# A change to a kernel

A Trainium2 kernel in Tile for eight cores. Each change is traced through the code before it is run; then its result is given, and at the end why.

## The inputs

From the reference program:

~~~python
kernel_name = 'mk_audio_tower_d1_tok_audfeat2048_r4_898000'
~~~

The reference program's inputs, by name, type and shape, before any split over the cores:

~~~text
x: bfloat16 [64, 750, 1]
L0_tok_W: bfloat16 [512, 128]
L0_tok_b: bfloat16 [512]
L0_attn_Wq: bfloat16 [512, 2048]
L0_attn_bq: bfloat16 [2048]
L0_attn_Wk: bfloat16 [512, 2048]
L0_attn_bk: bfloat16 [2048]
L0_attn_Wv: bfloat16 [512, 2048]
L0_attn_bv: bfloat16 [2048]
L0_attn_Wo: bfloat16 [2048, 512]
L0_attn_bo: bfloat16 [512]
L0_ffn_gate_w: bfloat16 [2816, 512]
L0_ffn_down_w: bfloat16 [512, 1408]
L0_ffn_gate_norm_w: bfloat16 [512]
L0_ffn_down_norm_w: bfloat16 [1408]
~~~

## The kernel

This version passes the check below.

~~~python
import concourse.bass as bass
from concourse import mybir
BF = mybir.dt.bfloat16
F16 = mybir.dt.float16
F32 = mybir.dt.float32
ALU = mybir.AluOpType
ACT = mybir.ActivationFunctionType
AX = mybir.AxisListType
AXES = ("core_a", "core_b", "hbm")
NB = 8
T = 10
D = 512
H = 16
INTER = 1408
GC = 352
DC = 64
NEG = -1.0e30
SCALE = 1.0 / (128.0 ** 0.5)
M16 = 1536.0
EPS = 1e-5
def input_shard_spec():
    return {
        "x": (AXES, None, None),
        "L0_attn_Wq": (None, AXES),
        "L0_attn_Wk": (None, AXES),
        "L0_attn_Wv": (None, AXES),
        "L0_attn_bv": (AXES,),
        "L0_attn_Wo": (AXES, None),
        "L0_ffn_gate_w": (AXES, None),
        "L0_ffn_down_w": (AXES, None),
    }
def kernel(tc, ins, outs):
    nc = tc.nc
    ET = mybir.EngineType
    with (
        tc.sbuf_pool(name="sb", bufs=1) as sb,
        tc.psum_pool(name="pf", bufs=1) as pf,
        tc.psum_pool(name="ps", bufs=4) as ps,
        tc.manual_schedule(engines={ET.PE, ET.Activation, ET.DVE, ET.Pool, ET.SP}),
    ):
        body(tc, nc, ins, outs, sb, pf, ps)
def body(tc, nc, ins, outs, sb, pf, ps):
    vec, act, pe, pool = nc.vector, nc.scalar, nc.tensor, nc.gpsimd
    out = outs[0].rearrange("b t d -> (b t) d")
    def bank(shape, dt=F32):
        return ps.tile(shape, dt, name="bank", tag="bank")
    def tile(shape, dt, name):
        return sb.tile(shape, dt, name=name)
    def row(name):
        return ins[name].rearrange("(o n) -> o n", o=1)
    def mm(o, lhsT, rhs, start, stop=True):
        pe.matmul(o, lhsT, rhs, start=start, stop=stop, skip_group_check=True)
    x8 = tile([NB, 750], BF, "x8")
    W = tile([128, 4, 129], BF, "W")
    brow = tile([1, 512], BF, "brow")
    wq = tile([128, 4, 256], BF, "wq")
    wk = tile([128, 4, 256], BF, "wk")
    gw = tile([88, 4, 512], BF, "gw")
    dw = tile([64, INTER], BF, "dw")
    wv = tile([128, 4, 256], BF, "wv")
    wo = tile([128, 2, 512], BF, "wo")
    cbq = tile([128, 8, 256], BF, "cbq")
    cbk = tile([128, 8, 256], BF, "cbk")
    cv4 = tile([128, 2, 4], BF, "cv4")
    nc.vector.memset(cv4[:], 0.0)
    borow = tile([1, 512], BF, "borow")
    g1 = tile([96, 512], BF, "g1")
    g2 = tile([96, INTER], BF, "g2")
    ld = nc.sync.dma_start
    ld(out=W[:, :, 0:128], in_=ins["L0_tok_W"].rearrange("(c d) p -> d c p", d=128))
    ld(out=W[:, :, 128:129], in_=ins["L0_tok_b"].rearrange("(c d o) -> d c o", d=128, o=1))
    ld(out=x8[:], in_=ins["x"].rearrange("b s o -> b (s o)"))
    ld(out=wq[:], in_=ins["L0_attn_Wq"].rearrange("(c d) n -> d c n", d=128))
    ld(out=brow[:], in_=row("L0_tok_b"))
    ld(out=gw[:], in_=ins["L0_ffn_gate_w"].rearrange("(r p) k -> p r k", p=88))
    ld(out=wk[:], in_=ins["L0_attn_Wk"].rearrange("(c d) n -> d c n", d=128))
    ld(out=wv[:], in_=ins["L0_attn_Wv"].rearrange("(c d) n -> d c n", d=128))
    ld(out=cv4[:].rearrange("p h j -> p (h j)")[:, 1:8:6], in_=ins["L0_attn_bv"].rearrange("(h d) -> d h", d=128))
    ld(out=borow[:], in_=row("L0_attn_bo"))
    act.preload_act_table(ACT.Exp)
    fillsrc = tile([128, 512], BF, "fillsrc")
    vec.memset(fillsrc[:], 0.0)
    mean_w = tile([128, 128], BF, "mean_w")
    vec.memset(mean_w[:], 1.0 / 512.0)
    ones = tile([1, 128], BF, "ones")
    vec.memset(ones[:], 1.0)
    ones32 = tile([128, 128], F32, "ones32")
    vec.memset(ones32[:], 1.0)
    wsum = tile([128, 3], F32, "wsum")
    vec.memset(wsum[:], 0.0)
    PT96 = tile([128, 3, 32], BF, "PT96")
    vec.memset(PT96[:], 0.0)
    PT80 = tile([128, 96], BF, "PT80")
    vec.memset(PT80[:], 0.0)
    st2 = tile([96, 2], F32, "st2")
    vec.memset(st2[:], 1.0)
    m16 = tile([128, 1], F32, "m16")
    vec.memset(m16[:], M16)
    nm16 = tile([128, 1], F32, "nm16")
    vec.memset(nm16[:], -M16)
    UT = [tile([128, 4, 96], BF, "UT%d" % i) for i in range(4)]
    for u in UT:
        vec.memset(u[:, :, 90:96], 0.0)
    wT = tile([32, 96], BF, "wT")
    vec.memset(wT[:, 90:96], 0.0)
    R2 = tile([128, 90], BF, "R2")
    st2b = tile([96, 4, 32], BF, "st2b")
    vec.memset(st2b[:], 0.0)
    irep = tile([96, 32], F32, "irep")
    Pblk = tile([96, 3, 128], BF, "Pblk")
    vec.memset(Pblk[:], 0.0)
    ident = tile([128, 128], BF, "ident")
    pool.memset(ident[:], 1.0)
    pool.affine_select(out=ident[:], in_=ident[:], pattern=[[-1, 128]], compare_op=ALU.is_equal,
                       fill=0.0, base=0, channel_multiplier=1)
    dTp = pf.tile([128, 11, DC], BF, name="dTp")
    LB = [pf.tile([128, 512], F32, name="LB%d" % i) for i in range(2)]
    L = [b[0:96, 0:256].rearrange("p (h t) -> p h t", h=8) for b in LB]
    h2f = pf.tile([128, 512], F32, name="h2")
    h2 = h2f[0:96, :]
    H = [h2f[0:96, 0:256], LB[0][0:96, 256:512]]
    def warm(b, n):
        for _ in range(n):
            mm(b[0:96, 0:256], mean_w[:, 0:96], fillsrc[:, 0:256], True)
    Mq = tile([128, 256], BF, "Mq")
    Mk = tile([128, 256], BF, "Mk")
    cqrow = tile([128, 256], BF, "cqrow")
    ckrow = tile([128, 256], BF, "ckrow")
    Mqall = tile([128, 8, 256], BF, "Mqall")
    Mkall = tile([128, 8, 256], BF, "Mkall")
    wsgall = tile([128, 8, 2], F32, "wsgall")
    wsdall = tile([128, 8, 1], F32, "wsdall")
    Mvo = [tile([128, 512], BF, "Mvo%d" % i) for i in range(2)]
    Mvoall = [tile([128, 8, n], BF, "Mvoall%d" % i) for i, n in enumerate((512, 256, 256))]
    E4 = tile([4, 512], BF, "E4")
    Eall = tile([32, 512], BF, "Eall")
    gT = [tile([128, 4, 176], BF, "gT%d" % i) for i in range(2)]
    gall = [tile([128, 8, 4, 176], BF, "gall%d" % i) for i in range(2)]
    dT = tile([128, 11, DC], BF, "dT")
    dall = tile([128, 8, 11, DC], BF, "dall")
    fin = [tile([80, 256], BF, "fin%d" % i) for i in range(2)]
    finall = [tile([80, 8, 256], BF, "finall%d" % i) for i in range(2)]
    shared = [Mqall[:], Mkall[:], cbq[0:97:32], cbk[0:97:32], wsgall[:], wsdall[:], Mvoall[0][:], Mvoall[1][:], Mvoall[2][:], Eall[:],
              gall[0][:], gall[1][:], dall[:], finall[0][:], finall[1][:]]
    with tc.collective(replica_groups=[list(range(8))], shared_outs=shared, sems=len(shared)) as cc:
        used = []
        def gather(dst, src, pat="R p f -> S p R f"):
            i = len(used)
            used.append(i)
            inc = cc.remote_dma_broadcast_einops(dst, src, remote_sem=cc.sems[i], repeat=pat)
            return lambda: cc.wait_inc(cc.sems[i], inc, acquire=[dst])
        ld(out=cbq[1:98:32], in_=ins["L0_attn_bq"].rearrange("(o r n) -> o r n", o=1, r=8).to_broadcast([4, 8, 256]))
        ld(out=cbk[1:98:32], in_=ins["L0_attn_bk"].rearrange("(o r n) -> o r n", o=1, r=8).to_broadcast([4, 8, 256]))
        phalf = tile([128, 1], F32, "phalf")
        pool.memset(phalf[:], 0.5)
        mhalf = tile([128, 1], F32, "mhalf")
        pool.memset(mhalf[:], -0.5)
        mone = tile([128, 1], F32, "mone")
        pool.memset(mone[:], -1.0)
        w32 = tile([96, 8, 2, 2], BF, "w32")
        pool.memset(w32[:], 1.0)
        ident16 = tile([128, 128], F16, "ident16")
        pool.tensor_copy(ident16[:], ident[:])
        repl = tile([32, 3, 32], BF, "repl")
        pool.tensor_copy(repl[:], ident[0:32, 0:32].unsqueeze(1).to_broadcast([32, 3, 32]))
        mask0 = tile([32, 32], BF, "mask0")
        pool.memset(mask0[:], NEG)
        for k in range(T):
            pool.affine_select(out=mask0[:], in_=mask0[:], pattern=[[-1, 32]], compare_op=ALU.not_equal,
                               fill=0.0, base=-3 * k, channel_multiplier=1)
        maskh = tile([32, 8, 32], BF, "maskh")
        pool.tensor_copy(maskh[:], mask0[:].unsqueeze(1).to_broadcast([32, 8, 32]))
        bones = tile([96, 3, 32], BF, "bones")
        pool.memset(bones[:], 1.0)
        pool.affine_select(out=bones[:], in_=bones[:], pattern=[[-32, 3], [0, 32]], compare_op=ALU.is_ge,
                           fill=0.0, base=0, channel_multiplier=1)
        pool.affine_select(out=bones[:], in_=bones[:], pattern=[[32, 3], [0, 32]], compare_op=ALU.is_ge,
                           fill=0.0, base=31, channel_multiplier=-1)
        warm(h2, 10)
        mps = bank([128, 129])
        for c in range(4):
            mm(mps[:], mean_w[:], W[:, c, :], c == 0, c == 3)
        Wc = tile([128, 4, 129], BF, "Wc")
        vec.tensor_tensor(out=Wc[:], in0=W[:], in1=mps[:].unsqueeze(1).to_broadcast([128, 4, 129]), op=ALU.subtract)
        wtp = bank([128, 4, 128], BF)
        for c in range(4):
            pe.transpose(wtp[:, c, :], W[:, c, 0:128], ident[:])
        WT = tile([128, 512], BF, "WT")
        act.copy(WT[:], wtp[:].rearrange("p c d -> p (c d)"))
        xt = bank([128, T, NB], BF)
        for n in range(T):
            pe.transpose(xt[:, n, :], x8[:, 64 * n:64 * n + 128], ident[0:NB, 0:NB])
        vec.tensor_copy(PT96[:, 0:2, 0:30].rearrange("p g (n b) -> p g n b", b=3),
                        xt[:, :, 0:6].rearrange("p n (g b) -> p g n b", g=2))
        vec.tensor_copy(PT96[:, 2, 0:30].rearrange("p (n b) -> p n b", b=3)[:, :, 0:2], xt[:, :, 6:8])
        act.copy(PT80[:, 0:80].rearrange("p (b n) -> p n b", b=NB), xt[:])
        mq = bank([128, 256])
        for c in range(4):
            mm(mq[:], Wc[:, c, 0:128], wq[:, c, :], c == 0, c == 3)
        act.copy(Mq[:], mq[:])
        wait_Mq = gather(Mqall[:], Mq[:])
        mm(h2, PT96[:].rearrange("p g t -> p (g t)"), WT[:], True, False)
        mm(h2, ones[:, 0:96], brow[:], False)
        vec.tensor_reduce(out=wsum[0:88, 0:1], in_=gw[:, 0:2, :], axis=AX.XY, op=ALU.add, apply_absolute_value=True)
        st = tile([96, 6], F32, "st")
        vec.bn_stats(out=st[:], in_=h2)
        mv1 = tile([96, 2], F32, "mv1")
        vec.bn_aggr(out=mv1[:], in_=st[:])
        vec.tensor_scalar(out=mv1[:, 1:2], in0=mv1[:, 1:2], scalar1=EPS, scalar2=None, op0=ALU.add)
        rstd = st2[:, 0:1]
        cqp = bank([128, 256])
        for c in range(4):
            mm(cqp[:], Wc[:, c, 128:129].to_broadcast([128, 128]), wq[:, c, :], c == 0)
        act.copy(cqrow[:], cqp[:])
        wait_cq = gather(cbq[0:97:32], cqrow[0:97:32])
        pool.tensor_tensor(out=st2[:, 0:1], in0=mv1[:, 1:2], in1=mhalf[0:96, :], op=ALU.pow)
        mk = bank([128, 256])
        for c in range(4):
            mm(mk[:], Wc[:, c, 0:128], wk[:, c, :], c == 0, c == 3)
        vec.tensor_copy(Mk[:], mk[:])
        wait_Mk = gather(Mkall[:], Mk[:])
        mvT = tile([128, 2, 128], BF, "mvT")
        def mv_mm(h):
            mv = bank([128, 129])
            for c in range(4):
                mm(mv[:], wv[:, c, 128 * h:128 * h + 128], Wc[:, c, :], c == 0, c == 3)
            act.copy(mvT[:, h, :], mv[:, 0:128])
            act.copy(cv4[:, h, 2 * h:2 * h + 1], mv[:, 128:129])
        mv_mm(0)
        mv_mm(1)
        ptok = bank([96, 128], BF)
        pe.transpose(ptok[:], PT96[:].rearrange("p g t -> p (g t)"), ident[:])
        ckp = bank([128, 256])
        for c in range(4):
            mm(ckp[:], Wc[:, c, 128:129].to_broadcast([128, 128]), wk[:, c, :], c == 0)
        act.copy(ckrow[:], ckp[:])
        Pn = tile([96, 128], BF, "Pn")
        vec.tensor_scalar(out=Pn[:], in0=ptok[:], scalar1=rstd, scalar2=None, op0=ALU.mult)
        pool.tensor_copy(wo[0:96, 0, 0:1], Pn[:, 0:1])
        ld(out=wo[:], in_=ins["L0_attn_Wo"].rearrange("(h d) n -> d h n", d=128))
        wait_ck = gather(cbk[0:97:32], ckrow[0:97:32])
        gabs = tile([88, 2, 512], BF, "gabs")
        act.activation(out=gabs[:], in_=gw[:, 2:4, :], func=ACT.Abs, accum_out=wsum[0:88, 1:2])
        wait_wsg = gather(wsgall[:], wsum[:, 0:2])
        pool.memset(dw[:, 0:1], 0.0)
        ld(out=dw[:], in_=ins["L0_ffn_down_w"][:, :])
        ld(out=g1[:], in_=row("L0_ffn_gate_norm_w").to_broadcast([96, 512]))
        ld(out=g2[:], in_=row("L0_ffn_down_norm_w").to_broadcast([96, INTER]))
        vec.tensor_copy(st2b[:, :, 0:2], st2[:].unsqueeze(1).to_broadcast([96, 4, 2]))
        pnp = bank([128, 96], BF)
        pe.transpose(pnp[:], Pn[:], ident[0:96, 0:96])
        PnT = tile([128, 90], BF, "PnT")
        vec.tensor_copy(PnT[:].rearrange("p (g t) -> p g t", g=3), pnp[:].rearrange("p (g t) -> p g t", g=3)[:, :, 0:30])
        r2p = bank([128, 96], BF)
        pe.transpose(r2p[:], st2b[:].rearrange("p q j -> p (q j)"), ident[0:96, 0:96])
        vec.tensor_copy(R2[:].rearrange("p (g t) -> p g t", g=3), r2p[:].rearrange("p (g t) -> p g t", g=3)[:, :, 0:30])
        vec.tensor_reduce(out=irep[:], in_=ident[0:96, 0:96].rearrange("p (g j) -> p j g", g=3), axis=AX.X, op=ALU.add)
        dg = tile([96, 32], BF, "dg")
        vec.tensor_scalar(out=dg[:], in0=irep[:], scalar1=rstd, scalar2=None, op0=ALU.mult)
        for g in range(3):
            vec.tensor_copy(Pblk[32 * g:32 * g + 32, g, :], Pn[32 * g:32 * g + 32, :])
        def mean_abs(wait, allt, n, name, P, sp):
            wait()
            k = allt.shape[1] * allt.shape[2]
            sp = sp[:, 0:k]
            pe.matmul(sp, ones32[:, 0:P], allt[:].rearrange("p r j -> p (r j)"), start=True, stop=True, skip_group_check=True)
            junk = tile([P, k], F32, name + "j")
            m = tile([P, 1], F32, name + "m")
            act.activation(out=junk[:], in_=sp, func=ACT.Identity, scale=1.0 / n, accum_out=m[:])
            inv = tile([P, 1], F32, name + "i")
            pool.tensor_scalar(out=m[:], in0=m[:], scalar1=EPS, scalar2=None, op0=ALU.max)
            pool.tensor_tensor(out=inv[:], in0=m[:], in1=mone[0:P, :], op=ALU.pow)
            return m, inv
        warm(LB[0], 4)
        wait_Mq()
        Q = tile([128, 3, 160, 3], BF, "Q")
        K = tile([128, 2, 8, 90], BF, "K")
        Qv = Q[:].rearrange("p g (n k) b -> p k (g n) b", k=16)
        qb = [bank([128, 4, 90]) for _ in range(4)]
        for blk in range(16):
            mm(qb[blk // 4][:, blk % 4, :], Mqall[:, blk // 2, 128 * (blk % 2):128 * (blk % 2) + 128], PnT[:], blk % 4 == 0, False)
        wait_cq()
        for k in range(4):
            for b4 in range(4):
                r, o = 2 * b4 + k // 2, 128 * (k % 2)
                mm(qb[b4][:, k, :], cbq[32 * b4:32 * b4 + 2, r, o:o + 128], R2[32 * b4:32 * b4 + 2, :], False)
        for b4 in range(4):
            src = qb[b4][:].rearrange("p k (m b) -> p k m b", b=3)
            (vec.tensor_copy, act.copy)[b4 % 2](Qv[:, 4 * b4:4 * b4 + 4], src)
        wait_Mk()
        kb = [b[:, 0:360].rearrange("p (k n) -> p k n", k=4) for b in (LB[0], LB[1], h2f)] + [bank([128, 4, 90])]
        for b4 in range(4):
            for k in range(4):
                mm(kb[b4][:, k, :], Mkall[:, 4 * (b4 % 2) + k, 128 * (b4 // 2):128 * (b4 // 2) + 128], PnT[:], k == 0, False)
        wait_ck()
        for k in range(4):
            for b4 in range(4):
                mm(kb[b4][:, k, :], cbk[32 * b4:32 * b4 + 2, 4 * (b4 % 2) + k, 128 * (b4 // 2):128 * (b4 // 2) + 128],
                   R2[32 * b4:32 * b4 + 2, :], False)
        def k_ev(b4, e):
            e(K[:, b4 // 2, 4 * (b4 % 2):4 * (b4 % 2) + 4, :], kb[b4][:])
        k_ev(0, vec.tensor_copy)
        k_ev(1, act.copy)
        wmg, wig = mean_abs(wait_wsg, wsgall, 2.0 * INTER * D, "g", 96, bank([96, 512]))
        gq = tile([88, 4, 512], F16, "gq")
        wait_Mvo = []
        def mvo(h):
            b = bank([128, 512])
            mm(b[:], mvT[:, h, :], wo[:, h, :], True)
            act.copy(Mvo[h][:], b[:])
        def mvo_ag(k):
            src = Mvo[0][:] if k == 0 else Mvo[1][:, 256 * (k - 1):256 * k]
            wait_Mvo.append(gather(Mvoall[k][:], src))
        k_ev(3, act.copy)
        mvo(0)
        mvo_ag(0)
        k_ev(2, vec.tensor_copy)
        for i in range(2):
            mm(L[i], repl[:].rearrange("p g j -> p (g j)"), maskh[:], True, False)
            for r in range(8):
                h = 2 * r + i
                for g in range(3):
                    mm(L[i][32 * g:32 * g + 30, r, 0:30], Q[:, g, h * T:h * T + T, :].rearrange("p t b -> p (t b)"),
                       K[:, i, r, 30 * g:30 * g + 30], False)
        mx = tile([96, 2, 8], F32, "mx")
        Ds = [tile([96, 4, 32], F32, "Ds%d" % i) for i in range(4)]
        Ex = [tile([96, 4, 32], BF, "Ex%d" % i) for i in range(4)]
        sm = tile([96, 2, 8], F32, "sm")
        A = [tile([96, 4, 32], BF, "A%d" % i) for i in range(4)]
        AT = [tile([96, 4, 32], BF, "AT%d" % i) for i in range(4)]
        wtmp = tile([96, 2, 8, 32], F32, "wtmp")
        wred = tile([96, 2, 8], F32, "wred")
        rbc = tile([96, 32], BF, "rbc")
        ub = [None] * 4
        wait_g = [None, None]
        vt, ac = vec.tensor_copy, act.copy
        def sl(ch):
            return ch // 2, slice(4 * (ch % 2), 4 * (ch % 2) + 4)
        def s_exp(ch):
            i, s = sl(ch)
            vec.tensor_reduce(out=mx[:, i, s], in_=L[i][:, s, :], axis=AX.X, op=ALU.max)
            vec.tensor_tensor(out=Ds[ch][:], in0=L[i][:, s, :], in1=mx[:, i, s].unsqueeze(2).to_broadcast([96, 4, 32]), op=ALU.subtract)
            act.activation(out=Ex[ch][:], in_=Ds[ch][:], func=ACT.Exp, scale=SCALE)
        def s_norm(ch):
            i, s = sl(ch)
            vec.tensor_reduce(out=sm[:, i, s], in_=Ex[ch][:], axis=AX.X, op=ALU.add)
            vec.reciprocal(out=sm[:, i, s], in_=sm[:, i, s])
            (pool if ch < 3 else vec).tensor_tensor(out=A[ch][:], in0=Ex[ch][:], op=ALU.mult,
                                                    in1=sm[:, i, s].unsqueeze(2).to_broadcast([96, 4, 32]))
        def s_t(ch):
            vec.transpose(out=AT[ch][:].rearrange("p h t -> p (h t)"), in_=A[ch][:].rearrange("p h t -> p (h t)"))
        def s_w(ch):
            i, s = sl(ch)
            pool.tensor_tensor(out=wtmp[:, i, s], in0=A[ch][:], in1=rbc[:].unsqueeze(1).to_broadcast([96, 4, 32]), op=ALU.mult)
        def u_mm(ch):
            ub[ch] = bank([128, 3, 4, 30])
            for g in range(3):
                mm(ub[ch][:, g], Pblk[:, g, :], AT[ch][:, :, 0:30].rearrange("p h (n b) -> p h b n", b=3), g == 0)
        def u_ev(ch, parts):
            lo = 0
            for e, n in parts:
                e(UT[ch][:, lo:lo + n, 0:90].rearrange("p h (g j) -> p h g j", g=3),
                  ub[ch][:, :, lo:lo + n, :].rearrange("p g h j -> p h g j"))
                lo += n
        def o_mm(ch, ks=range(4), half=None):
            i, s = sl(ch)
            for k in ks:
                if half is None:
                    for j in range(2):
                        mm(H[j], UT[ch][:, k, :], Mvoall[0][:, s.start + k, 256 * j:256 * j + 256], False, False)
                else:
                    mm(H[half], UT[ch][:, k, :], Mvoall[1 + half][:, s.start + k, :], False, False)
        gtp = [None, None]
        def gate_t(j):
            gtp[j] = bank([128, 4, 2, 88], F16)
            for kc in range(4):
                for r in range(2):
                    pe.transpose(gtp[j][:, kc, r, :], gq[:, 2 * j + r, kc * 128:kc * 128 + 128], ident16[0:88, 0:88])
        def gate_ev(j):
            act.activation(out=gT[j][:], in_=gtp[j][:].rearrange("p a r n -> p a (r n)"), func=ACT.Sign, bias=nm16[:])
        def gate_ag(j):
            wait_g[j] = gather(gall[j][:], gT[j][:], "R p c f -> S p R c f")
        def gate_q(lo, n):
            pool.tensor_scalar(out=gq[:, lo:lo + n, :], in0=gw[:, lo:lo + n, :], scalar1=wig[0:88, :], scalar2=M16,
                               op0=ALU.mult, op1=ALU.add)
        gate_q(0, 2)
        s_exp(0)
        mvo(1)
        fb = bank([128, 512])
        warm(fb, 2)
        rbp = fb[0:96, 0:32]
        mm(rbp, bones[:].rearrange("p g j -> p (g j)"), dg[:], True)
        s_exp(1)
        e4 = bank([4, 512])
        for h in range(2):
            mm(e4[:], cv4[:, h, :], wo[:, h, :], h == 0, h == 1)
        for j in range(2):
            js = slice(256 * j, 256 * j + 256)
            mm(H[j], PT80[:], WT[:, js], True, False)
            mm(H[j], ones[:, 0:96], brow[:, js], False, False)
            mm(H[j], ones[:, 0:96], borow[:, js], False, False)
        act.copy(rbc[:], rbp)
        act.copy(E4[:], e4[:])
        s_norm(0)
        wait_E = gather(Eall[:], E4[:], "R p f -> S (R p) f")
        mvo_ag(1)
        mvo_ag(2)
        gate_q(2, 1)
        s_exp(2)
        s_t(0)
        s_norm(1)
        u_mm(0)
        u_ev(0, [(ac, 4)])
        gate_t(0)
        for kc in range(11):
            pe.transpose(dTp[:, kc, :], dw[:, kc * 128:kc * 128 + 128], ident[0:64, 0:64])
        s_exp(3)
        s_t(1)
        s_norm(2)
        s_w(0)
        u_mm(1)
        dabs = tile([128, 11, DC], BF, "dabs")
        act.activation(out=dabs[:], in_=dTp[:], func=ACT.Abs, accum_out=wsum[:, 2:3])
        wait_wsd = gather(wsdall[:], wsum[:, 2:3])
        u_ev(1, [(ac, 4)])
        gate_ev(0)
        s_norm(3)
        s_t(2)
        s_t(3)
        s_w(1)
        s_w(2)
        wait_Mvo[0]()
        o_mm(0)
        u_mm(2)
        u_ev(2, [(vt, 4)])
        u_mm(3)
        u_ev(3, [(ac, 4)])
        gate_ag(0)
        s_w(3)
        gate_q(3, 1)
        o_mm(1)
        for i in range(2):
            vec.tensor_reduce(out=wred[:, i], in_=wtmp[:, i], axis=AX.X, op=ALU.add)
            vec.tensor_copy(w32[:, :, i, 0], wred[:, i, :])
        wait_Mvo[1]()
        o_mm(2, half=0)
        wmd, wid = mean_abs(wait_wsd, wsdall, 1.0 * INTER * D, "d", 128, bank([128, 512]))
        wtp2 = bank([32, 96], BF)
        pe.transpose(wtp2[:], w32[:].rearrange("p r i j -> p (r i j)"), ident[0:96, 0:96])
        vec.tensor_copy(wT[:, 0:90].rearrange("p (g b n) -> p g b n", g=3, b=3),
                        wtp2[:].rearrange("p (g t) -> p g t", g=3)[:, :, 0:30].rearrange("p g (n b) -> p g b n", b=3))
        o_mm(3, half=0)
        wait_E()
        mm(H[0], wT[:], Eall[:, 0:256], False)
        st3 = tile([96, 2, 6], F32, "st3")
        vec.bn_stats(out=st3[:, 0], in_=H[0])
        wait_Mvo[2]()
        o_mm(2, half=1)
        mm(H[1], wT[:], Eall[:, 256:512], False)
        o_mm(3, half=1)
        vec.bn_stats(out=st3[:, 1], in_=H[1])
        gate_t(1)
        gate_ev(1)
        act.preload_act_table(ACT.Silu)
        m2 = tile([96, 2], F32, "m2")
        vec.bn_aggr(out=m2[:], in_=st3[:])
        dz = tile([128, 11, DC], F16, "dz")
        act.activation(out=dz[:], in_=dTp[:], func=ACT.Identity, scale=wid[:], bias=m16[:])
        y1 = tile([96, 512], F32, "y1")
        for j in range(2):
            js = slice(256 * j, 256 * j + 256)
            vec.scalar_tensor_tensor(out=y1[:, js], in0=H[j], scalar=m2[:, 0:1], in1=g1[:, js], op0=ALU.subtract, op1=ALU.mult)
        q1 = tile([96, 1], F32, "q1")
        pool.tensor_scalar(out=q1[:], in0=m2[:, 1:2], scalar1=1.0 + EPS, scalar2=EPS * EPS, op0=ALU.mult, op1=ALU.add)
        pool.tensor_tensor(out=q1[:], in0=q1[:], in1=phalf[0:96, :], op=ALU.pow)
        gate_ag(1)
        q1s = tile([96, 1], F32, "q1s")
        pool.tensor_scalar(out=q1s[:], in0=q1[:], scalar1=EPS / 127.0, scalar2=0.0, op0=ALU.mult, op1=ALU.add)
        a1 = tile([96, 1], F32, "a1")
        vec.tensor_reduce(out=a1[:], in_=y1[:], axis=AX.X, op=ALU.max, apply_absolute_value=True)
        t1 = tile([96, 1], F32, "t1")
        vec.tensor_scalar(out=t1[:], in0=a1[:], scalar1=1.0 / 127.0, scalar2=q1s[:], op0=ALU.mult, op1=ALU.max)
        f1 = tile([96, 1], F32, "f1")
        vec.reciprocal(out=f1[:], in_=t1[:])
        xq = tile([96, 512], F16, "xq")
        xT = tile([128, 4, 96], BF, "xT")
        warm(LB[1], 22)
        xp = []
        for j in range(2):
            js = slice(256 * j, 256 * j + 256)
            vec.tensor_scalar(out=xq[:, js], in0=y1[:, js], scalar1=f1[:], scalar2=M16, op0=ALU.mult, op1=ALU.add)
            xp.append(bank([128, 2, 96], F16))
            for c in range(2):
                pe.transpose(xp[j][:, c, :], xq[:, 256 * j + 128 * c:256 * j + 128 * c + 128], ident16[0:96, 0:96])
        act.activation(out=xT[:, 0:2, :], in_=xp[0][:], func=ACT.Identity, bias=nm16[:])
        act.activation(out=dT[:], in_=dz[:], func=ACT.Sign, bias=nm16[:])
        wait_d = gather(dall[:], dT[:], "R p c f -> S p R c f")
        vec.tensor_scalar(out=xT[:, 2:4, :], in0=xp[1][:], scalar1=-M16, scalar2=None, op0=ALU.add)
        ag = tile([96, 1], F32, "ag")
        rq1 = tile([96, 1], F32, "rq1")
        vec.reciprocal(out=rq1[:], in_=q1[:])
        vec.tensor_scalar(out=ag[:], in0=t1[:], scalar1=rq1[:], scalar2=wmg[0:96, :], op0=ALU.mult, op1=ALU.mult)
        hh = tile([96, 4, GC], BF, "hh")
        y2 = tile([96, 4, GC], BF, "y2")
        g2v = g2[:].rearrange("p (r n) -> p r n", r=4)
        amx = tile([96, 4], F32, "amx")
        ssq = tile([96, 6], F32, "ssq")
        sq = tile([96, GC], BF, "sq")
        eag = tile([96, 1], F32, "eag")
        vec.tensor_scalar(out=eag[:], in0=ag[:], scalar1=ag[:], scalar2=1.0 / (EPS * INTER), op0=ALU.mult, op1=ALU.mult)
        vec.reciprocal(out=ssq[:, 5:6], in_=eag[:])
        sgs, yps = [None] * 5, [None] * 5
        stages = ((0, 0, 2), (0, 2, 2), (1, 0, 2), (1, 2, 1), (1, 3, 1))
        def g_mm(st_):
            j, r, n = stages[st_]
            if r == 0:
                wait_g[j]()
            gp = bank([96, n, 176])
            up = bank([96, n, 176])
            for c in range(4):
                mm(gp[:], xT[:, c, :], gall[j][:, r:r + n, c, :], c == 0, c == 3)
            sgs[st_] = tile([96, n, 176], F32, "sg%d" % st_)
            act.activation(out=sgs[st_][:], in_=gp[:], func=ACT.Silu, scale=ag[:])
            for c in range(4):
                mm(up[:], xT[:, c, :], gall[j][:, 4 + r:4 + r + n, c, :], c == 0, c == 3)
            yps[st_] = up
        def g_part(st_, n=None):
            j, r, m = stages[st_]
            sel = (slice(None), slice(r, r + (n or m)), slice(176 * j, 176 * j + 176))
            return hh[sel], y2[sel], g2v[sel]
        def g_hh(st_):
            vec.tensor_tensor(out=g_part(st_)[0], in0=sgs[st_][:], in1=yps[st_][:], op=ALU.mult)
        def g_y(st_, e=vec):
            hs, ys, gs = g_part(st_)
            e.tensor_tensor(out=ys, in0=hs, in1=gs, op=ALU.mult)
        def g_mx(st_):
            vec.tensor_reduce(out=amx[:, st_:st_ + 1], in_=g_part(st_, 2)[1], axis=AX.XY, op=ALU.max, apply_absolute_value=True)
        def g_sq(st_):
            n = stages[st_][2]
            act.activation(out=sq[:, 0:176 * n].rearrange("p (a b) -> p a b", a=n), in_=g_part(st_)[0], func=ACT.Square,
                           accum_out=ssq[:, st_:st_ + 1])
        h2s = tile([96, 512], F32, "h2s")
        g_mm(0)
        g_mm(1)
        g_hh(0)
        g_sq(0)
        g_y(0)
        g_mx(0)
        act.copy(h2s[:, 0:256], H[0])
        g_mm(2)
        g_hh(1)
        g_sq(1)
        g_y(1)
        g_mx(1)
        act.copy(h2s[:, 256:512], H[1])
        g_mm(3)
        g_hh(2)
        g_y(2)
        g_mm(4)
        g_sq(2)
        g_hh(3)
        g_sq(3)
        g_y(3, pool)
        g_mx(2)
        g_hh(4)
        g_sq(4)
        g_y(4)
        g_mx(3)
        vpre = tile([96, 1], F32, "vpre")
        vec.tensor_reduce(out=vpre[:], in_=ssq[:], axis=AX.X, op=ALU.add)
        pwi = tile([96, 1], F32, "pwi")
        pool.tensor_tensor(out=pwi[:], in0=vpre[:], in1=mhalf[0:96, :], op=ALU.pow)
        a2 = tile([96, 1], F32, "a2")
        vec.tensor_reduce(out=a2[:], in_=amx[:], axis=AX.X, op=ALU.max)
        ra2 = tile([96, 1], F32, "ra2")
        vec.reciprocal(out=ra2[:], in_=a2[:])
        vec.tensor_scalar(out=ra2[:], in0=ra2[:], scalar1=127.0, scalar2=None, op0=ALU.mult)
        f2 = tile([96, 1], F32, "f2")
        vec.tensor_scalar(out=f2[:], in0=pwi[:], scalar1=127.0 * INTER ** 0.5 / EPS, scalar2=ra2[:], op0=ALU.mult, op1=ALU.min)
        hq = tile([96, INTER], F16, "hq")
        y2f = y2[:].rearrange("p r n -> p (r n)")
        hT = tile([128, 11, 96], BF, "hT")
        warm(LB[1], 12)
        for _ in range(7):
            mm(LB[1][0:96, 0:352], mean_w[0:96, 0:96], y2[:, 3, :], True)
        ops = [bank([96, 256]), None]
        def d_mm(j, lo, hi):
            for c in range(lo, hi):
                mm(ops[j][:], hT[:, c, :], dall[:, 4 * j:4 * j + 4, c, :], c == 0, c == 10)
        def q_h(lo, hi, on_act):
            sel = slice(128 * lo, 128 * hi)
            if on_act:
                act.activation(out=hq[:, sel], in_=y2f[:, sel], func=ACT.Identity, scale=f2[:], bias=m16[0:96, :])
            else:
                vec.tensor_scalar(out=hq[:, sel], in0=y2f[:, sel], scalar1=f2[:], scalar2=M16, op0=ALU.mult, op1=ALU.add)
        def q_t(lo, hi, on_act):
            hp = bank([128, hi - lo, 96], F16)
            for c in range(lo, hi):
                pe.transpose(hp[:, c - lo, :], hq[:, 128 * c:128 * c + 128], ident16[0:96, 0:96])
            if on_act:
                act.activation(out=hT[:, lo:hi, :], in_=hp[:], func=ACT.Identity, bias=nm16[:])
            else:
                vec.tensor_scalar(out=hT[:, lo:hi, :], in0=hp[:], scalar1=-M16, scalar2=None, op0=ALU.add)
        for lo, hi in ((0, 2), (2, 5), (5, 11)):
            q_h(lo, hi, False)
        q_t(0, 2, True)
        q_t(2, 5, True)
        q_t(5, 11, False)
        wait_d()
        ad = tile([96, 1], F32, "ad")
        rf2 = tile([96, 1], F32, "rf2")
        wmdc = tile([96, 1], F32, "wmdc")
        vec.tensor_scalar(out=wmdc[:], in0=wmd[0:96, :], scalar1=INTER ** 0.5, scalar2=None, op0=ALU.mult)
        vec.reciprocal(out=rf2[:], in_=f2[:])
        vec.tensor_scalar(out=ad[:], in0=rf2[:], scalar1=pwi[:], scalar2=wmdc[:], op0=ALU.mult, op1=ALU.mult)
        d_mm(0, 0, 11)
        ops[1] = bank([96, 256])
        ov = out.rearrange("(r i) d -> i r d", r=8)
        waits = []
        for j in range(2):
            if j:
                d_mm(1, 0, 11)
            vec.scalar_tensor_tensor(out=fin[j][:], in0=ops[j][0:80, :], scalar=ad[0:80, :], in1=h2s[0:80, 256 * j:256 * j + 256],
                                     op0=ALU.mult, op1=ALU.add)
            waits.append(gather(finall[j][:], fin[j][:]))
        for j in range(2):
            waits[j]()
            (nc.sync, nc.scalar)[j].dma_start(out=ov[:, :, 256 * j:256 * j + 256], in_=finall[j][:])
~~~

## The check

Each version is built for the chip and then run in the instruction-level simulator with its race detector on. The run must end, and the outputs must be finite and agree with the reference within bounds. A version can fail by a data race, a semaphore race, a deadlock, NaN or inf, wrong values, a read of memory that it has not written, or a refusal by the build. The simulator fills memory that was never written with NaN and refuses most reads of bytes that still belong to an earlier tile. Tile gives a tile its slot at its first write; tiles of one tag take their slots in the order in which the code first writes them, while other ready work may be reordered; a deadlock over slots is found when the kernel is built. The race detector takes semaphore waits and drains, with what follows from them, as order. Queue order serves between TensorE's matmuls and transposes, except in the row-tile case below; on another engine it does not order a compute instruction's write after an earlier compute instruction's read, whatever the distance. It also counts as data races, when nothing orders them, two engines on one PSUM bank and 32-partition quadrant, reads included; two matmuls from different row tiles of one tiling mode into one bank and quadrant; and two Pool instructions in which different Q7 cores both read or both write the same 16 partitions, the cores being counted from each operand's start partition. A wait on an engine's compute instruction covers its earlier compute instructions. Most reads of SBUF or PSUM bytes last written under another tensor's name are refused, padding included.

## Change 1, to the kernel above

~~~diff
--- before.py
+++ after.py
@@ -1,5 +1,7 @@
 import concourse.bass as bass
 from concourse import mybir
+from concourse.libnrt import CoreAddress
+from concourse.replica_groups import get_dma_mask_from_physical, logical_to_physical_core_id
 BF = mybir.dt.bfloat16
 F16 = mybir.dt.float16
 F32 = mybir.dt.float32
@@ -138,7 +140,6 @@
     gall = [tile([128, 8, 4, 176], BF, "gall%d" % i) for i in range(2)]
     dT = tile([128, 11, DC], BF, "dT")
     dall = tile([128, 8, 11, DC], BF, "dall")
-    fin = [tile([80, 256], BF, "fin%d" % i) for i in range(2)]
     finall = [tile([80, 8, 256], BF, "finall%d" % i) for i in range(2)]
     shared = [Mqall[:], Mkall[:], cbq[0:97:32], cbk[0:97:32], wsgall[:], wsdall[:], Mvoall[0][:], Mvoall[1][:], Mvoall[2][:], Eall[:],
               gall[0][:], gall[1][:], dall[:], finall[0][:], finall[1][:]]
@@ -616,13 +617,25 @@
         d_mm(0, 0, 11)
         ops[1] = bank([96, 256])
         ov = out.rearrange("(r i) d -> i r d", r=8)
-        waits = []
         for j in range(2):
             if j:
                 d_mm(1, 0, 11)
-            vec.scalar_tensor_tensor(out=fin[j][:], in0=ops[j][0:80, :], scalar=ad[0:80, :], in1=h2s[0:80, 256 * j:256 * j + 256],
-                                     op0=ALU.mult, op1=ALU.add)
-            waits.append(gather(finall[j][:], fin[j][:]))
+            vec.scalar_tensor_tensor(out=finall[j][:, 0, :], in0=ops[j][0:80, :], scalar=ad[0:80, :],
+                                     in1=h2s[0:80, 256 * j:256 * j + 256], op0=ALU.mult, op1=ALU.add)
+        base = len(used)
+        for arm in tc.SwitchCoreId([mybir.EngineType.Pool]):
+            rank = arm.logical % 8
+            def phys(r):
+                return logical_to_physical_core_id(arm.logical - rank + r, arm.node_id_4)
+            if rank == 0:
+                inc = sum(get_dma_mask_from_physical(phys(r), phys(0)).bit_count() for r in range(1, 8))
+                for j in range(2):
+                    cc.wait_inc(cc.sems[base + j], inc, acquire=[finall[j][:, 1:8, :]])
+            else:
+                to = CoreAddress.from_physical(phys(0))
+                mask = get_dma_mask_from_physical(phys(rank), phys(0))
+                for j in range(2):
+                    cc.remote_dma(finall[j][:, rank, :], finall[j][:, 0, :], remote_sem=cc.sems[base + j],
+                                  pid=to.pnc, routing_id=to.rid, dma_engine_mask=mask)
         for j in range(2):
-            waits[j]()
             (nc.sync, nc.scalar)[j].dma_start(out=ov[:, :, 256 * j:256 * j + 256], in_=finall[j][:])
~~~

### Trace

1. Hunks in the diff's order.
- Imports: two names, `CoreAddress` and `get_dma_mask_from_physical, logical_to_physical_core_id`. No buffer.
- The two `fin` tiles, [80, 256] BF, go: 512 bytes per partition each.
- The tail: `waits` and the last two `gather` calls go. The DVE result goes to `finall[j][:, 0, :]`. A Pool switch over core ids follows. Rank 0 waits on `cc.sems[base + j]`; ranks 1 to 7 send slot 0 to slot `rank` of core 0.
- The last loop loses `waits[j]()` and keeps the store of all of `finall[j][:]`, on SP for j=0 and ACT for j=1.

2. Removed tiles. Is `fin` read anywhere else? It was written by the `scalar_tensor_tensor` and read by `gather(finall[j][:], fin[j][:])`. Both lines are replaced, so no reader is left. SBUF falls by 1024 bytes per partition; no space question arises.

3. Semaphore index. `base = len(used)` must land on an unused entry. The earlier gathers are Mq, cq, Mk, ck, wsg, Mvo 0, E, Mvo 1, Mvo 2, wsd, gate 0, gate 1 and d, which is 13. So `base` is 13 and the indices are 13 and 14. `shared` has 10 + 2 + 1 + 2 = 15 entries and `sems=len(shared)` is 15. Both indices exist, and no earlier gather increments either. This closes on the count.

4. The new DVE operands. `finall[j][:, 0, :]` is 80 partitions by 256 BF, the shape of `ops[j][0:80, :]` and of the `h2s` slice. One tensor input is PSUM and one is SBUF, both from partition 0; the scalar `ad[0:80, :]` is an SBUF [P, 1] operand at partition 0. The Trainium skill's VectorE page gives the quadrant hazard to two SBUF tensor inputs starting in different quadrants; that is not met. The output is SBUF, so PSUM's narrow-write rule does not apply.

5. PSUM. Does `ops[1]` collide with the read of `ops[0]`? `d_mm(1, 0, 11)` writes the tile from `ops[1] = bank([96, 256])`, a different live tile from `ops[0]`. These lines are not altered. The removed gathers never touched PSUM.

6. Rank 0, the writes. For j=0, DVE writes slot 0 locally; senders 1 to 7 write slots 1 to 7. With the tile [80, 8, 256] BF, slot r starts at byte 512·r in each partition: slot 1 at 512, slot 4 at 2048, slot 7 at 3584 to 4096. Each slot has one writer, so no overlap exists between the local write and any remote one, nor between two senders.

7. Rank 0, the wait. `inc` sums the bit counts of the seven masks to `phys(0)`; each sender passes the mask of its own `phys(rank)` to `phys(0)`. The terms match pair by pair. If a remote DMA posts one increment per engine in its mask, the total is met exactly when all seven have ended. Could the wait be met by a subset? Under that reading, no: it needs the full sum. The body of `remote_dma` is left out, so its exact increment is not shown. The Trainium skill's DMA page says each participating engine's last descriptor adds one after its data, which fits the bit count. Sem 13 and sem 14 are separate, so the halves do not mix.

8. Rank 0, the store. Does the store follow the wait? `cc.wait_inc(..., acquire=[finall[j][:, 1:8, :]])` names the bytes that the store reads, and slot 0 comes from DVE in the same tile. Tile tracks tile accesses and generates the semaphores from Pool and DVE to SP and ACT. With the acquire inside an arm, how the switch joins is left out. On the printed lines rank 0 obtains all eight slots.

9. Ranks 1 to 7, sending. Is the source ready? `finall[j][:, 0, :]` is written by DVE and read by `remote_dma` on Pool, a tracked dependency in a tile. The later store also reads slot 0, and two reads do not conflict. The destination address is `finall`, a shared output of the collective. The old code made no earlier use of these bytes, so a fast sender cannot overwrite a live value on core 0.

10. Ranks 1 to 7, the store. The last loop lies outside the `for arm in tc.SwitchCoreId(...)` block, so every core executes it:
`(nc.sync, nc.scalar)[j].dma_start(out=ov[:, :, 256 * j:256 * j + 256], in_=finall[j][:])`.
Who writes slots 1 to 7 on rank 1? Its own DVE line writes only slot 0. Its `remote_dma` names `finall[j][:, 1, :]`, but with `pid=to.pnc, routing_id=to.rid` of `phys(0)`, so those bytes land in core 0's SBUF. No other rank addresses rank 1: `to` is always `CoreAddress.from_physical(phys(0))`. The same holds for a middle rank, 4, and for the last, 7. On each, bytes 512 to 4095 of 80 partitions in each half have no writer.

11. Could earlier work have written those bytes under that name? A search for `finall` gives the allocation, the `shared` list, the DVE write, the two arms and the store. There is no memset. Before the change the broadcast filled all eight slots on every core, via `repeat` pattern "R p f -> S p R f" and the wait on each core. That coverage was removed with `waits[j]()`.

12. Could the store's read be harmless because only core 0's output counts? The printed code gives no output shard spec, and nothing restricts the store to rank 0. Which cores' outputs the comparison reads is not printed. The read itself, however, occurs on seven cores whatever is compared, and the check's rule names a read of memory that was not written as a failure. Those bytes are NaN in the simulator, and the store reads them for rows 10 to 79 of `out` on those cores. With `ov` as "(r i) d -> i r d" and r=8, 80 rows per r, the tensor has 640 rows; so rows 80 to 639 are the affected ones, not 10 to 79.

13. Correction and order of effects. On ranks 1 to 7, rows 0 to 79 of `out` would receive that rank's own slot, which is also the wrong block for rank r, and rows 80 to 639 would receive unwritten data. The unwritten read comes at the store.

14. Hang. Does any core wait for something not sent? Only rank 0 waits, on seven sends that all seven others issue without waiting on rank 0. No cycle exists. The earlier thirteen gathers and their waits are unchanged.

15. Weighing. Indices, shapes, increments and rank 0's data path close. The fault that remains is certain on every schedule: seven cores store `finall[j][:]` with only slot 0 written there. It is met first as a read of never-written memory. The residual chance of passing rests on a check that looks only at core 0 and lets the other cores' store go by. The forecast is a failure by reading unwritten memory.

Verdict before the run: it reads memory that it has not written, or goes out of bounds (chance of passing: 30 in 100).

### Result

The version read memory that it had not written, or went out of bounds.

~~~text
concourse.bass_interp.WorkerFailure: Worker process crashed during simulation: 2 (exit code 1), 3 (exit code 1), 4 (exit code 1), 5 (exit code 1), 6 (exit code 1), 7 (exit code 1), 8 (exit code 1)
Worker 2 raised RuntimeError: Attempt to read data for sbuf tensor finall0_196 (id: 62) accessed memory that's partially uninitialized
(The other workers' errors are in this exception's `raised`, and on stderr.)
~~~

## Trying a fix

Step 10 found this fault. Workers 2 to 8 are ranks 1 to 7; worker 2's `finall0_196` is `finall[0]`, with only slot 0 written. The store must belong to rank 0 alone, so both stores move into its Pool arm, behind each `cc.wait_inc`; the unguarded loop goes.

~~~diff
--- before.py
+++ after.py
@@ -632,4 +632,5 @@
                 for j in range(2):
                     cc.wait_inc(cc.sems[base + j], inc, acquire=[finall[j][:, 1:8, :]])
+                    pool.dma_start(out=ov[:, :, 256 * j:256 * j + 256], in_=finall[j][:])
             else:
                 to = CoreAddress.from_physical(phys(0))
@@ -638,4 +639,2 @@
                     cc.remote_dma(finall[j][:, rank, :], finall[j][:, 0, :], remote_sem=cc.sems[base + j],
                                   pid=to.pnc, routing_id=to.rid, dma_engine_mask=mask)
-        for j in range(2):
-            (nc.sync, nc.scalar)[j].dma_start(out=ov[:, :, 256 * j:256 * j + 256], in_=finall[j][:])
~~~

Only rank 0 now reads all eight slots, after the DVE write and the arm's announced count; ranks 1 to 7 read only slot 0. The main new risk is that their `out` stays unwritten, which fails if the check compares every core. A smaller one is the store on Pool's queue inside the arm. No tile or semaphore is added. Passing is somewhat likelier than not. Chance of passing: 66 in 100.

The patched version passed the check.

The run confirms that rank 0's arm gathers and stores both halves within the check, though not on a chip. The patch cures the fault. It gives up issuing the stores from SP and ACT, and leaves `out` unwritten on ranks 1 to 7. "The store must belong to rank 0 alone" is too strong: filling slots 1 to 7 on every core would also give the store written bytes. The code shows no second place to mend.

## Why change 1 failed

The check's rule decides: a version fails by reading memory that it has not written. Before the change, `gather(finall[j][:], fin[j][:])` filled all eight slots on every core, and `waits[j]()` made the store of `finall[j][:]` wait for them.

A chip has no such check: in the failing version the seven cores would store stale bytes into their own outputs, while core 0's is unaffected as far as the code shows (not run). If only core 0's output is compared, as the patched version's pass suggests, the wrong bytes stay out of the comparison and only the checker objects.

The trace in hindsight. The forecast was right, by the real cause: step 10 found it, and step 11 excluded an earlier writer.

Step 1's "two names" is false: the diff imports three names on two lines. Step 12's "rows 10 to 79" is false; eight slots of 80 rows give 80 to 639, as the same step then says. Step 14's "Only rank 0 waits" is false: `cc.wait_inc` by itself holds no engine, and the join pads the other arms, so a dependent store after it waits for the largest count on every core. Step 8's semaphore from Pool is wrong for the same reason: the store itself waits for the announced count.

Steps 7 and 8 rested on left-out bodies of `remote_dma` and the switch. The patched version's pass shows, for its stores inside the arm, that the announced count is reached and that no unordered remote increment was reported. It also bears on step 12's open question: an `out` left unwritten on the other seven cores is accepted, so their outputs are likely not compared.

To carry over. When an all-core gather becomes a gather to one core, check whether the code after the switch still reads the whole buffer on the cores that now receive nothing.
